# Causal mask moved from TensorE matmuls into a fused VectorE add, negate and minimum over the attention scores, with finer score semaphores

A Trainium2 kernel in raw Bass, reviewed for correctness before it was run.

## The reference

~~~python
import numpy as np
import jax
import jax.numpy as jnp
def _softmax(x, axis=-1):
    return jax.nn.softmax(x, axis=axis)
def _gelu(x):
    return jax.nn.gelu(x, approximate=True)
def _silu(x):
    return jax.nn.silu(x)
def _sigmoid(x):
    return jax.nn.sigmoid(x)
def _layernorm(x, axis=-1, eps=1e-05):
    m = jnp.mean(x, axis=axis, keepdims=True)
    v = jnp.var(x, axis=axis, keepdims=True)
    return (x - m) / jnp.sqrt(v + eps)
def _scatter_add(tgt, idx, src, axis=0):
    return tgt.at[idx].add(src)
def _segment_sum(src, seg, n):
    return jax.ops.segment_sum(src, seg, n)
kernel_name = 'mk_prb_d1_jaxref_r8_0a79ff'
def setup_inputs(seed: int=0):
    np.random.seed(seed)
    _w = jnp.asarray
    def _L0_attn_setup():
        import jax, jax.numpy as jnp
        import numpy as np
        D_MODEL = 128
        N_HEADS = 16
        D_HEAD = 64
        LAMBDA_INIT = 0.8
        key = jax.random.key(seed)
        ks = jax.random.split(key, 6)
        B, S = (2, 256)
        std = 0.02
        x = jax.random.normal(ks[0], (B, S, D_MODEL), dtype=jnp.float32)
        Wq = jax.random.normal(ks[1], (D_MODEL, 2 * N_HEADS * D_HEAD), dtype=jnp.float32) * std
        Wk = jax.random.normal(ks[2], (D_MODEL, 2 * N_HEADS * D_HEAD), dtype=jnp.float32) * std
        Wv = jax.random.normal(ks[3], (D_MODEL, 2 * N_HEADS * D_HEAD), dtype=jnp.float32) * std
        Wo = jax.random.normal(ks[4], (N_HEADS * D_HEAD, D_MODEL), dtype=jnp.float32) * std
        lq1 = jnp.zeros((D_HEAD,), dtype=jnp.float32)
        lk1 = jnp.zeros((D_HEAD,), dtype=jnp.float32)
        lq2 = jnp.zeros((D_HEAD,), dtype=jnp.float32)
        lk2 = jnp.zeros((D_HEAD,), dtype=jnp.float32)
        return {'x': x, 'Wq': Wq, 'Wk': Wk, 'Wv': Wv, 'Wo': Wo, 'lq1': lq1, 'lk1': lk1, 'lq2': lq2, 'lk2': lk2}
    _L0_attn_in = _L0_attn_setup()
    def _L0_ffn_setup():
        import jax, jax.numpy as jnp
        import numpy as np
        T, Z, D_DIM = (8, 256, 128)
        N_EXP, P_SLOT, H = (64, 32, 128)
        LN_EPS = 1e-05
        key = jax.random.key(seed)
        k = jax.random.split(key, 5)
        s = 0.02
        return {'x': jax.random.normal(k[0], (T, Z, D_DIM), dtype=jnp.float32), 'phi_w': jax.random.normal(k[1], (N_EXP * P_SLOT, D_DIM), dtype=jnp.float32) * s, 'phi_b': jax.random.normal(k[2], (N_EXP * P_SLOT,), dtype=jnp.float32) * s, 'expert_w': jax.random.normal(k[3], (N_EXP, D_DIM, H), dtype=jnp.float32) * s, 'expert_b': jax.random.normal(k[4], (N_EXP, H), dtype=jnp.float32) * s}
    _L0_ffn_in = _L0_ffn_setup()
    _d = {'L0_attn_x': _L0_attn_in['x'], 'L0_attn_Wq': _L0_attn_in['Wq'], 'L0_attn_Wk': _L0_attn_in['Wk'], 'L0_attn_Wv': _L0_attn_in['Wv'], 'L0_attn_Wo': _L0_attn_in['Wo'], 'L0_attn_lq1': _L0_attn_in['lq1'], 'L0_attn_lk1': _L0_attn_in['lk1'], 'L0_attn_lq2': _L0_attn_in['lq2'], 'L0_attn_lk2': _L0_attn_in['lk2'], 'L0_ffn_phi_w': _L0_ffn_in['phi_w'], 'L0_ffn_phi_b': _L0_ffn_in['phi_b'], 'L0_ffn_expert_w': _L0_ffn_in['expert_w'], 'L0_ffn_expert_b': _L0_ffn_in['expert_b']}
    _x0 = _d['L0_attn_x']
    _d['L0_attn_x'] = jax.random.normal(jax.random.fold_in(jax.random.key(seed), 1), (16, 256, 128), dtype=_x0.dtype)
    del _x0
    return _d
def reference(L0_attn_x, L0_attn_Wq, L0_attn_Wk, L0_attn_Wv, L0_attn_Wo, L0_attn_lq1, L0_attn_lk1, L0_attn_lq2, L0_attn_lk2, L0_ffn_phi_w, L0_ffn_phi_b, L0_ffn_expert_w, L0_ffn_expert_b):
    def _L0_attn_ref(x, Wq, Wk, Wv, Wo, lq1, lk1, lq2, lk2):
        import jax, jax.numpy as jnp
        import numpy as np
        D_MODEL = 128
        N_HEADS = 16
        D_HEAD = 64
        LAMBDA_INIT = 0.8
        B, S, D = x.shape
        h, dh = (N_HEADS, D_HEAD)
        q = (x @ Wq).reshape(B, S, 2, h, dh)
        k = (x @ Wk).reshape(B, S, 2, h, dh)
        v = (x @ Wv).reshape(B, S, 2, h, dh)
        q1, q2 = (q[:, :, 0], q[:, :, 1])
        k1, k2 = (k[:, :, 0], k[:, :, 1])
        v1, v2 = (v[:, :, 0], v[:, :, 1])
        scale = 1.0 / jnp.sqrt(jnp.asarray(dh, dtype=x.dtype))
        lam = jnp.exp(jnp.dot(lq1, lk1)) - jnp.exp(jnp.dot(lq2, lk2)) + LAMBDA_INIT
        causal = jnp.tril(jnp.ones((S, S), dtype=bool))
        neg_inf = jnp.asarray(-1e+30, dtype=x.dtype)
        s1 = jnp.einsum('bshd,bthd->bhst', q1, k1) * scale
        s2 = jnp.einsum('bshd,bthd->bhst', q2, k2) * scale
        s1 = jnp.where(causal, s1, neg_inf)
        s2 = jnp.where(causal, s2, neg_inf)
        a1 = jax.nn.softmax(s1, axis=-1)
        a2 = jax.nn.softmax(s2, axis=-1)
        o = jnp.einsum('bhst,bthd->bshd', a1, v1) - lam * jnp.einsum('bhst,bthd->bshd', a2, v2)
        o = o.reshape(B, S, h * dh) * (1.0 - LAMBDA_INIT)
        return o @ Wo
    def _L0_ffn_ref(x, phi_w, phi_b, expert_w, expert_b):
        import jax, jax.numpy as jnp
        import numpy as np
        T, Z, D_DIM = (8, 256, 128)
        N_EXP, P_SLOT, H = (64, 32, 128)
        LN_EPS = 1e-05
        t, z, d = x.shape
        n = expert_w.shape[0]
        p = phi_w.shape[0] // n
        logits = (jnp.einsum('tzd,ed->tze', x, phi_w) + phi_b).reshape(t, z, n, p)
        D = jax.nn.softmax(logits, axis=3)
        C = jax.nn.softmax(logits, axis=2)
        X_tilde = jnp.einsum('tznp,tzd->npd', D, x)
        X_tilde = jnp.clip(X_tilde, -33000.0, 65000.0)
        mu = jnp.mean(X_tilde, axis=-1, keepdims=True)
        var = jnp.mean(jnp.square(X_tilde - mu), axis=-1, keepdims=True)
        X_tilde = (X_tilde - mu) * jax.lax.rsqrt(var + LN_EPS)
        X_tilde = jnp.tanh(X_tilde)
        Y_tilde = jnp.einsum('npd,ndH->npH', X_tilde, expert_w) + expert_b[:, None, :]
        Y = jnp.einsum('tznp,npH->tzH', C, Y_tilde)
        return Y
    x = L0_attn_x
    xn = _layernorm(x, axis=-1)
    x = x + _L0_attn_ref(xn, L0_attn_Wq, L0_attn_Wk, L0_attn_Wv, L0_attn_Wo, L0_attn_lq1, L0_attn_lk1, L0_attn_lq2, L0_attn_lk2) + _L0_ffn_ref(xn, L0_ffn_phi_w, L0_ffn_phi_b, L0_ffn_expert_w, L0_ffn_expert_b)
    return x
_drawn_inputs = setup_inputs
def setup_inputs(seed=0):
    import zlib
    import numpy as np
    out = dict(_drawn_inputs(seed))
    spreads = {'L0_attn_lq1': (0.0, 2.0),
     'L0_attn_lk1': (0.0, 2.0),
     'L0_attn_lq2': (0.0, 0.8),
     'L0_attn_lk2': (0.0, 0.8)}
    factors = {'L0_attn_Wq': 8.0,
     'L0_attn_Wk': 8.0,
     'L0_attn_Wv': 8.0,
     'L0_attn_Wo': 8.0,
     'L0_ffn_phi_b': 64.0,
     'L0_ffn_phi_w': 8.0,
     'L0_ffn_expert_w': 8.0,
     'L0_ffn_expert_b': 55.394}
    for name, (base, spread) in spreads.items():
        noise = np.random.default_rng([zlib.crc32(name.encode()), seed]).standard_normal(out[name].shape)
        drawn = base * np.exp(spread * noise) if base else spread * noise
        out[name] = jnp.asarray(drawn.astype(out[name].dtype))
    for name, factor in factors.items():
        out[name] = (out[name] * factor).astype(out[name].dtype)
    return out
~~~

## The kernel before

This version passed the check below.

Parts that the change does not touch are left out, as marked.

~~~python
from contextlib import ExitStack
import numpy as np
import concourse.bass as bass
from concourse import mybir
from concourse.alu_op_type import AluOpType as ALU
F32 = mybir.dt.float32
F32R = mybir.dt.float32r
BF16 = mybir.dt.bfloat16
ACT = mybir.ActivationFunctionType
AX = mybir.AxisListType
P = 128
NB, S, D = 16, 256, 128
NT = NB * S
NTT = NT // P
DH = 64
NH = 16
NHH = 2 * NH
G = 4
NG = NHH // G
GV = G * DH
NPAIR = NB // 2
PT = 2 * S
NU = NG * NPAIR
NV = 2 * NU
NE, NP_, NS_ = 64, 32, 2048
NST = NS_ // P
BK = 512
EB = BK // NP_
LAMBDA_INIT = 0.8
OUT_SCALE = 1.0 - LAMBDA_INIT
SCORE_SCALE = DH ** -0.5
EPS = 1e-5
MASKED = -1e30
ITER = NTT
EW = NE // 8
def wait(eng, sem, value):
    if value > 0:
        eng.wait_ge(sem, value)
def live(i, n):
    return 0 <= i < n
def f32(ap):
    return ap.bitcast(F32)
def product3(pe, out, w_hi, w_lo, m_hi, m_lo, start=True, stop=True):
    pe.matmul(out, w_hi, m_hi, start=start, stop=False, skip_group_check=True)
    pe.matmul(out, w_hi, m_lo, start=False, stop=False, skip_group_check=True)
    return pe.matmul(out, w_lo, m_hi, start=False, stop=stop, skip_group_check=True)
def group_view(w, g):
    return w.rearrange("p (s k r e d) -> k e p s r d", s=2, r=2, e=2, d=DH)[g // 2, g % 2]
def load_projections(eng, env, g):
    raw = env["a_raw"][:].rearrange("p (n s r d) -> p n s r d", n=2, s=2, r=2)
    for n, name in enumerate(("wq", "wk")):
        eng.dma_start(raw[:, n], group_view(env[name], g)).then_inc(env["a_raw_in"], 16)
def load_values(eng, env, g):
    eng.dma_start(env["v_raw"][:].rearrange("p (s r d) -> p s r d", s=2, r=2),
                  group_view(env["wv"], g)).then_inc(env["v_raw_in"], 16)
# ... lines 56 to 59 left out
def value_halves(env):
    for n, scale in enumerate((OUT_SCALE, env["neg_lam"][:])):
        cols = slice(n * P, (n + 1) * P)
        yield scale, env["v_raw"][:, cols], [w[:, cols] for w in env["v_w"]]
def projections_high(nc, act, env, g):
    act.wait_ge(env["a_raw_in"], 32 * (g + 1))
# ... lines 66 to 70 left out
def values_high(nc, act, env, g):
    act.wait_ge(env["v_raw_in"], 16 * (g + 1))
    for scale, src, dst in value_halves(env):
        nc.scalar.activation(dst[0], src, ACT.Identity, scale=scale).then_inc(env["v_hi"], 1)
def values_low(nc, dve, env, g):
    for n, (scale, src, dst) in enumerate(value_halves(env)):
        dve.wait_ge(env["v_hi"], 2 * g + n + 1)
        nc.vector.scalar_tensor_tensor(out=dst[1], in0=src, scalar=scale, in1=f32(dst[0]), op0=ALU.mult,
                                       op1=ALU.subtract).then_inc(env["v_lo"], 1)
def output_high(nc, act, env, g):
# ... lines 81 to 86 left out
def setup_phase(nc, env):
    NBANK = 6
    with ExitStack() as ctx:
        def sb(name, shape, dt=F32):
            return ctx.enter_context(nc.sbuf_tensor(name, shape, dt))
        def sem(name):
            return ctx.enter_context(nc.semaphore(name))
# ... lines 94 to 106 left out
        ps = ctx.enter_context(nc.psum_tensor("ps_setup", [P, NBANK, BK], F32))
        x_loaded = [sem(f"x_loaded{c}") for c in range(4)]
        loaded = {n: sem("loaded_" + n) for n in ("phi", "l")}
        s_const = sem("s_const")
        job_done = sem("job_done")
        hi_out = sem("hi_out")
# ... lines 113 to 117 left out
        lam_exp = sem("lam_exp")
        ident, identb, mask = env["ident"], env["identb"], env["mask"]
        xT, phiT, x_sb, neg_lam = env["xT"], env["phiT"], env["xn"], env["neg_lam"]
        x_tiles = env["x"].rearrange("(t p) d -> p t d", p=P)
        QT = NTT // 4
        N_DVE = 5
        jobs = [("phi", i) for i in range(4)] + [("x", i) for i in range(8)]
        def parts(kind, i):
            return [t[:, i * BK:(i + 1) * BK] for t in (phiT if kind == "phi" else xT)]
        block = ctx.enter_context(nc.Block())
        @block.sync
        def _(sp):
            for c in (0, 2):
                sp.dma_start(x_sb[:, c * QT:(c + 1) * QT, :], x_tiles[:, c * QT:(c + 1) * QT, :]
                             ).then_inc(x_loaded[c], 16)
            for i, v in enumerate(("lq1", "lk1", "lq2", "lk2")):
                sp.dma_start(lqk[:, i, :], env[v].partition_broadcast(P)).then_inc(loaded["l"], 16)
            sp.dma_start(phi_w[:], env["phi_w"].rearrange("(t p) d -> p t d", p=P)).then_inc(loaded["phi"], 16)
            load_output(sp, env, 0)
            sp.dma_start(env["bias"][:], env["phi_b"].partition_broadcast(P)).then_inc(env["bias_in"], 16)
            for q in range(2):
                sp.wait_ge(hi_out, 4 + q + 1)
                sp.wait_ge(lo_out, 4 + q + 1)
                for h in range(2):
                    sp.dma_start(f32(env["xs"][q][h][:]), f32(xT[h][:, q * PT:(q + 1) * PT])
                                 ).then_inc(env["xs_in"][q], 16)
                if q == 0:
                    for h in range(2):
                        sp.dma_start(f32(env["fx"][h][:]), f32(xT[h][:, 0:P])).then_inc(env["fx_in"], 16)
        @block.gpsimd
        def _(pool):
            for t in (ident, identb):
                nc.gpsimd.memset(t[:], 0.0).then_inc(s_const, 1)
            nc.gpsimd.memset(mask[:], 0.0).then_inc(s_const, 1)
            pool.wait_ge(s_const, 3)
            for t in (ident, identb):
                nc.gpsimd.affine_select(out=t[:], in_=t[:], compare_op=ALU.not_equal, fill=1.0, base=0,
                                        pattern=[[-1, P]], channel_multiplier=1).then_inc(s_const, 1)
            nc.gpsimd.affine_select(out=mask[:], in_=mask[:], compare_op=ALU.is_ge, fill=MASKED, base=0,
                                    pattern=[[0, G], [-1, P]], channel_multiplier=1).then_inc(s_const, 1)
            nc.gpsimd.memset(env["o_acc"][:], 0.0)
            nc.gpsimd.memset(env["xt_acc"][:], 0.0)
        @block.scalar
        def _(act):
            for c in (1, 3):
                act.dma_start(x_sb[:, c * QT:(c + 1) * QT, :], x_tiles[:, c * QT:(c + 1) * QT, :]
                              ).then_inc(x_loaded[c], 16)
            load_projections(act, env, 0)
            load_values(act, env, 0)
            def take_hi(n):
                act.wait_ge(job_done, n + 1)
                nc.scalar.activation(parts(*jobs[n])[0], ps[:, n % NBANK, :], ACT.Copy).then_inc(hi_out, 1)
            act.wait_ge(ln_step, 1)
            nc.scalar.activation(root[:], var[:], ACT.Sqrt).then_inc(var_root, 1)
            act.wait_ge(lam_step, 2)
            nc.scalar.activation(lexp[:], ldot[:], ACT.Exp).then_inc(lam_exp, 1)
            for n in range(4):
                take_hi(n)
            projections_high(nc, act, env, 0)
            act.wait_ge(ln_step, 7)
            for t in range(4 * N_DVE, NTT):
                ins = nc.scalar.activation(x_sb[:, t, :], x_sb[:, t, :], ACT.Identity, bias=shift[:, t:t + 1],
                                           scale=rstd[:, t:t + 1])
                if t % 4 == 3:
                    ins.then_inc(xn_act, 1)
# ... lines 183 to 188 left out
        def _(dve):
# ... lines 190 to 198 left out
            dve.drain()
            nc.vector.tensor_scalar(var[:], mv[:, :, 1], EPS, None, ALU.add).then_inc(ln_step, 1)
            dve.wait_ge(loaded["l"], 64)
            nc.vector.tensor_tensor(lprod[:], lqk[:, 0:4:2, :], lqk[:, 1:4:2, :], ALU.mult).then_inc(lam_step, 1)
            dve.wait_ge(lam_step, 1)
            nc.vector.tensor_reduce(ldot[:], lprod[:], AX.X, ALU.add).then_inc(lam_step, 1)
            dve.wait_ge(var_root, 1)
            nc.vector.reciprocal(quot[:], root[:]).then_inc(ln_step, 1)
            dve.wait_ge(ln_step, 2)
            nc.vector.tensor_tensor(quot[:], quot[:], var[:], ALU.mult).then_inc(ln_step, 1)
            dve.wait_ge(ln_step, 3)
            nc.vector.tensor_tensor(quot[:], quot[:], root[:], ALU.add).then_inc(ln_step, 1)
            dve.wait_ge(ln_step, 4)
            nc.vector.tensor_scalar(quot[:], quot[:], 0.5, None, ALU.mult).then_inc(ln_step, 1)
# ... lines 213 to 231 left out
            dve.wait_ge(lam_step, 3)
            nc.vector.tensor_scalar(neg_lam[:], lam[:], LAMBDA_INIT, -OUT_SCALE, ALU.add, ALU.mult).then_inc(lam_step, 1)
            for n in range(4, len(jobs)):
                take_lo(n)
# ... lines 236 to 238 left out
        def _(pe):
            pe.wait_ge(s_const, 6)
            for n, (kind, i) in enumerate(jobs):
                if n >= NBANK:
                    pe.wait_ge(hi_out, n - NBANK + 1)
# ... lines 244 to 246 left out
                if kind == "x":
                    if i < N_DVE:
                        pe.wait_ge(xn_dve, i + 1)
                    else:
                        pe.wait_ge(xn_act, i - N_DVE + 1)
                for j in range(4):
                    src = phi_w if kind == "phi" else x_sb
                    mm = pe.transpose(ps[:, n % NBANK, j * P:(j + 1) * P], src[:, 4 * i + j, :], ident[:])
                mm.then_inc(job_done, 1)
def main_phase(nc, env):
    with ExitStack() as ctx:
        def sb(name, shape, dt=F32):
            return ctx.enter_context(nc.sbuf_tensor(name, shape, dt))
        def psum(name, banks):
            return ctx.enter_context(nc.psum_tensor(name, [P, banks, BK], F32))
        def sem(name):
            return ctx.enter_context(nc.semaphore(name))
# ... lines 264 to 301 left out
        NQ = NST // 4
        NDVE = NST // 2
        LAST = NTT - 1
        BANKS = (dict(v0=0, v1=1, wo=0, lg=1, xt=0),
# ... lines 306 to 309 left out
        SB = (1, 2, 0)
# ... lines 311 to 323 left out
        x_sb, xs, a_w, v_w, wo_w = env["xn"], env["xs"], env["a_w"], env["v_w"], env["wo_w"]
        fx, bias, c_dram = env["fx"], env["bias"], env["c_dram"]
        PER = NPAIR // 2
        block = ctx.enter_context(nc.Block())
# ... lines 328 to 332 left out
        def _(sp):
            def load_xs(unit, q, pair):
                if not live(unit, NU):
                    return
                wait(sp, v_mm, 2 * (unit - 1))
                for h in range(2):
# ... lines 339 to 396 left out
        def _(pe):
            last_use = {}
            def take_bank(b, by, count):
                if b in last_use:
                    wait(pe, *last_use[b])
                last_use[b] = (by, count)
                return ps_tu[:, b, :]
            def transposes(v, q, k):
                if k == 0:
                    pe.wait_ge(norm_done, v + 1)
                n = 3 * v + k
                bank = ps_t[:, (q + k) % 2, :]
                wait(pe, t_out, n - 1)
                for i in range(4):
                    if k == 2:
                        src = e1[q][:, slot_of(i), P:S]
                    elif i % 2 == 0:
                        src = e0[q][:, 2 * k + i // 2, :]
                    else:
                        src = e1[q][:, slot_of(2 * k + i // 2), 0:P]
                    mm = pe.transpose(bank[:, i * P:(i + 1) * P], src, ident[:])
                mm.then_inc(t_mm, 1)
            def scores(v, j, unit):
                b, q = j % 2, (j // 2) % 2
                if b == 0:
                    pe.wait_ge(qk_dve, 2 * (unit + 1))
                    pe.wait_ge(qk_act, 2 * (unit + 1))
                for n, k in enumerate(SB):
                    wait(pe, exp_done, 3 * (v - 1) + n + 1)
                    heads = G if k == 0 else 2
                    masked = ps_s[:, k, :].rearrange("p (h t) -> p h t", h=heads)
                    if k > 0:
                        masked = masked[:, :, P:S]
                    pe.matmul(masked, identb[:], mask[:, 0:heads, :], start=True, stop=False, skip_group_check=True)
                def head(i, tile):
                    rows, c0 = slice((i % 2) * DH, (i % 2 + 1) * DH), b * S
                    queries = qk[q][rows, i // 2, c0 + tile * P:c0 + (tile + 1) * P]
                    keys = qk[q][rows, 2 + i // 2, c0:c0 + (tile + 1) * P]
                    if tile == 0:
                        out = ps_s[:, 0, i * P:(i + 1) * P]
                    else:
                        out = ps_s[:, 1 + i % 2, (i // 2) * S:(i // 2 + 1) * S]
                    return pe.matmul(out, queries, keys, start=False, stop=True, skip_group_check=True)
                head(0, 1)
                head(1, 0)
                head(3, 0).then_inc(odd_half, 1)
                head(2, 1).then_inc(s_mm[1], 1)
                head(1, 1)
                head(3, 1).then_inc(s_mm[2], 1)
                pe.wait_ge(odd_half, v + 1)
                head(0, 0)
                head(2, 0).then_inc(s_mm[0], 1)
            def logits(t, j):
                pe.wait_ge(fx_in, 32 * (t + 1))
                out = take_bank(BANKS[j]["lg"], lg_out, 4 * t + j + 1)
                product3(pe, out, fx[0][:], fx[1][:], phiT[0][:, j * BK:(j + 1) * BK],
                         phiT[1][:, j * BK:(j + 1) * BK]).then_inc(lg_mm, 1)
            def dispatch(t, j):
                if j == 0:
                    pe.wait_ge(fxn_in, 16 * (t + 1))
                pe.wait_ge(d_norm, 4 * t + j + 1)
                out = take_bank(xt_bank(t, j), xt_out, 4 * t + j + 1)
                pe.matmul(out, fxn[:], bank_of(disp, t, j), start=True, stop=True).then_inc(xt_mm, 1)
            def output(v, j, unit):
                b, q = j % 2, (j // 2) % 2
                if b == 0:
                    pe.wait_ge(v_out, 2 * (unit + 1))
                    wait(pe, o_lo, unit)
                pe.wait_ge(t_out, 3 * (v + 1))
                for part in range(3):
                    for i in range(G) if part == 2 else (2 * part, 2 * part + 1):
                        rows, cols = slice((i % 2) * DH, (i % 2 + 1) * DH), slice(i * DH, (i + 1) * DH)
                        if part < 2:
                            mm = pe.matmul(ps_o[rows, 0, b * S:(b + 1) * S], v_sb[q][:, 2 * b, cols],
                                           pT[:, part, (i % 2) * S:(i % 2 + 1) * S],
                                           start=(b == 0 and part == 0), stop=False, skip_group_check=True)
                        else:
                            mm = pe.matmul(ps_o[rows, 0, b * S + P:(b + 1) * S], v_sb[q][:, 2 * b + 1, cols],
                                           pT[:, 2, i * P:(i + 1) * P], start=False, stop=(i >= G - 2),
                                           skip_group_check=True)
                mm.then_inc(av_mm, 1)
            def project(unit, q, g, i, b):
                if i == 0:
                    pe.wait_ge(env["a_hi"], g + 1)
                    pe.wait_ge(env["a_lo"], g + 1)
                    pe.wait_ge(xs_in[q], 32 * (unit // 2 + 1))
                out = take_bank(b, qk_dve if i < 2 else qk_act, 2 * unit + i % 2 + 1)
                product3(pe, out, a_w[0][:, i * P:(i + 1) * P], a_w[1][:, i * P:(i + 1) * P],
                         xs[q][0][:], xs[q][1][:]).then_inc(qk_mm, 1)
# ... lines 486 to 501 left out
            def step(it, j, g, kk):
# ... lines 503 to 508 left out
                if j % 2 == 1:
                    def qk_part(i):
                        if live(unit + 1, NU):
                            project(unit + 1, (j // 2 + 1) % 2, g + 1 if (kk, j) == (PER - 1, 3) else g, i, use[f"p{i}"])
                    turn(0)
                    qk_part(0)
# ... lines 515 to 518 left out
                    qk_part(3)
                else:
                    turn(0)
                    if live(unit, NU):
# ... lines 523 to 527 left out
                    if live(unit - 2, NU) and v != NV + 2:
                        times_wo(unit - 2, g - 1 if kk == 0 else g, use["wo"])
                if live(v, NV):
                    scores(v, j, unit)
# ... lines 532 to 556 left out
            for c in range(NQ):
                pe.wait_ge(xh_out, c + 1)
                for t in range(4 * c, 4 * c + 4):
                    for r in range(4):
                        e = 4 * t + r
                        mm = pe.matmul(free_banks[c][NP_ * r:NP_ * (r + 1), (t % 4) * P:(t % 4 + 1) * P],
                                       xhT[:, t * P + NP_ * r:t * P + NP_ * (r + 1)],
                                       expert_weights(env, e, 1)[:, 0, :], start=True, stop=True,
                                       skip_group_check=True)
                mm.then_inc(y_mm, 1)
        @block.scalar
        def _(act):
            def transposed_out(v, q, k):
                if live(v, NV):
                    act.wait_ge(t_mm, 3 * v + k + 1)
                    wait(act, av_mm, v)
                    nc.scalar.activation(pT[:, k, :], ps_t[:, (q + k) % 2, :], ACT.Copy).then_inc(t_out, 1)
            def softmax_exp(v, j):
                q = j % 2
                wait(act, t_mm, 3 * (v - 1))
                wait(act, inv_done, v - 1)
                for n, k in enumerate(SB):
                    act.wait_ge(max_done, 3 * v + n + 1)
                    heads, width = (G, P) if k == 0 else (2, S)
                    for i in range(heads):
                        h = i if k == 0 else 2 * (k - 1) + i
                        c = h if k == 0 else G + h
                        dst = e0[q][:, h, :] if k == 0 else e1[q][:, h, :]
                        ins = nc.scalar.activation(dst, ps_s[:, k, i * width:(i + 1) * width], ACT.Exp,
                                                   bias=neg_max[:, q, c:c + 1], accum_out=total[:, q, c:c + 1])
                    ins.then_inc(exp_done, 1)
            def take_v(unit, j, half):
                if live(unit, NU):
                    act.wait_ge(v_mm, 2 * unit + half + 1)
                    wait(act, av_mm, 2 * (unit - 1))
                    nc.scalar.activation(v_sb[(j // 2) % 2][:, 2 * half:2 * half + 2, :],
                                         ps_tu[:, BANKS[j][f"v{half}"], :].rearrange("p (t n) -> p t n", t=2),
                                         ACT.Copy).then_inc(v_out, 1)
            def take_keys(unit, q, i, b):
                act.wait_ge(qk_mm, G * unit + i + 1)
                nc.scalar.activation(qk[q][:, i, :], ps_tu[:, b, :], ACT.Copy).then_inc(qk_act, 1)
            def step(it, j, g, kk):
                v = 4 * it + j
                unit = 2 * it + j // 2
                if j % 2 == 0:
                    if live(unit - 2, NU):
                        act.wait_ge(av_mm, 2 * (unit - 1))
                        wait(act, wo_mm, unit - 2)
                        nc.scalar.activation(o_t[0][:], ps_o[:, 0, :], ACT.Copy).then_inc(o_hi, 1)
                    transposed_out(v - 2, j % 2, 0)
                    take_v(unit, j, 0)
                    transposed_out(v - 2, j % 2, 1)
                    take_v(unit, j, 1)
                    transposed_out(v - 2, j % 2, 2)
                else:
                    for k in range(3):
                        transposed_out(v - 2, j % 2, k)
# ... lines 614 to 646 left out
            for c in range(NQ):
                part = xslot[:, 4 * c:4 * c + 4, :]
                if 4 * c < NDVE:
                    act.wait_ge(xhat, c + 1)
                    nc.scalar.activation(part, part, ACT.Tanh).then_inc(th, 1)
                else:
                    for t in range(4 * c, 4 * c + 4):
                        ins = nc.scalar.activation(xslot[:, t, :], xslot[:, t, :], ACT.Tanh, bias=shift[:, t:t + 1],
                                                   scale=rstd[:, t:t + 1])
                    ins.then_inc(th, 1)
            for c in range(NQ):
                act.wait_ge(xh_mm, c + 1)
                nc.scalar.activation(xhT[:, c * BK:(c + 1) * BK], free_banks[c], ACT.Copy).then_inc(xh_out, 1)
            for c in range(NQ):
                act.wait_ge(y_out, c + 1)
                part = slice(4 * c, 4 * c + 4)
                nc.scalar.activation(env["y_t"][0][:, part, :], env["eb"][:, part, :], ACT.Copy).then_inc(y_hi, 1)
        @block.vector
        def _(dve):
            def bank_max(v, j):
                q = j % 2
                for n, k in enumerate(SB):
                    dve.wait_ge(s_mm[k], v + 1)
                    if n == 0:
                        wait(dve, exp_done, 3 * (v - 1))
                    heads = G if k == 0 else 2
                    c = 0 if k == 0 else G + 2 * (k - 1)
                    nc.vector.tensor_reduce(neg_max[:, q, c:c + heads],
                                            ps_s[:, k, :].rearrange("p (h t) -> p h t", h=heads),
                                            AX.X, ALU.max, negate=True).then_inc(max_done, 1)
            def take_queries(unit, q, i, b):
                dve.wait_ge(qk_mm, G * unit + i + 1)
                nc.vector.tensor_scalar(qk[q][:, i, :], ps_tu[:, b, :], SCORE_SCALE, None, ALU.mult
                                        ).then_inc(qk_dve, 1)
            def next_queries(it, j, i):
                unit = 2 * it + j // 2 + 1
                if live(unit, NU):
                    take_queries(unit, (j // 2 + 1) % 2, i, BANKS[j][f"p{i}"])
            def take_slots(t, j):
                if live(t, NTT):
                    dve.wait_ge(xt_mm, 4 * t + j + 1)
                    wait(dve, xt_out, 4 * (t - 1) + j + 1)
                    acc = xt_acc[:, j * BK:(j + 1) * BK]
                    nc.vector.tensor_tensor(acc, ps_tu[:, xt_bank(t, j), :], acc, ALU.add).then_inc(xt_out, 1)
            def inverse(v, q):
                if live(v, NV):
                    dve.wait_ge(exp_done, 3 * v + 3)
                    wait(dve, norm_done, v - 1)
                    nc.vector.reciprocal(inv[:, q, :], total[:, q, :]).then_inc(inv_done, 1)
            def take_logits(t, j):
                if t == 0 and j == 0:
                    dve.wait_ge(bias_in, 16)
                dve.wait_ge(lg_mm, 4 * t + j + 1)
                if t >= 2:
                    dve.wait_ge(c_bank, 3 * (t - 2) + max(j, 1))
                    dve.wait_ge(c_stored[t % 2][j], 16 * (t // 2))
                nc.vector.tensor_tensor(bank_of(logit, t, j), ps_tu[:, BANKS[j]["lg"], :],
                                        bias[:, j * BK:(j + 1) * BK], ALU.add).then_inc(lg_out, 1)
            def group_max(t, j):
                n = 4 * t + j
                dve.wait_ge(lg_out, n + 1)
                wait(dve, d_sub, n - 3)
                nc.vector.tensor_reduce(gmax[:, j, :], by_expert(bank_of(logit, t, j)), AX.X,
                                        ALU.max).then_inc(g_done, 1)
            def slot_max(t, j):
                if live(t, NTT) and j > 0:
                    wait(dve, m_bank, 3 * t + j - 1)
                    wait(dve, m_done, t)
                    before = bank_of(logit, t, 0) if j == 1 else m_run[:]
                    nc.vector.tensor_tensor(m_run[:], before, bank_of(logit, t, j), ALU.max).then_inc(m_bank, 1)
            def slot_max_end(t):
                if live(t, NTT):
                    dve.wait_ge(m_bank, 3 * (t + 1))
                    wait(dve, m_done, t)
                    nc.vector.tensor_reduce(m_all[:, t % 2 * NP_:(t % 2 + 1) * NP_],
                                            m_run[:].rearrange("p (e s) -> p s e", s=NP_), AX.X,
                                            ALU.max).then_inc(m_done, 1)
            def dispatch_sum(t, j):
                if live(t, NTT):
                    dve.wait_ge(d_exp, 4 * t + j + 1)
                    nc.vector.tensor_reduce(dsum[:, j, :], by_expert(bank_of(disp, t, j)), AX.X,
                                            ALU.add).then_inc(d_sum, 1)
            def dispatch_inverse(t, j):
                if live(t, NTT):
# ... lines 731 to 734 left out
            def slot_sum(t):
                if live(t, NTT):
                    dve.wait_ge(c_bank, 3 * (t + 1))
                    wait(dve, c_sum, t)
                    nc.vector.tensor_reduce(c_all[:, t * NP_:(t + 1) * NP_],
                                            by_expert(c_run[:]).rearrange("p e s -> p s e"), AX.X,
                                            ALU.add).then_inc(c_sum, 1)
            def slot_inverse(t):
                if live(t, NTT):
                    dve.wait_ge(c_sum, t + 1)
                    part = c_all[:, t * NP_:(t + 1) * NP_]
                    nc.vector.reciprocal(part, part).then_inc(c_inv, 1)
            def take_wo(unit, b):
                dve.wait_ge(wo_mm, unit + 1)
                wait(dve, wo_out, unit)
                o = o_acc[:, (unit % NPAIR) * PT:(unit % NPAIR + 1) * PT]
                nc.vector.tensor_tensor(o, ps_tu[:, b, :], o, ALU.add).then_inc(wo_out, 1)
            def step(it, j, g, kk):
                v = 4 * it + j
                unit = 2 * it + j // 2
                inverse(v - 1, (j + 1) % 2)
                if j % 2 == 1:
# ... lines 757 to 763 left out
                    if live(g, NG) and (kk, j) == (0, 3) and g > 0:
                        output_low(nc, dve, env, g)
                else:
                    if live(unit - 2, NU):
                        dve.wait_ge(o_hi, unit - 1)
# ... lines 769 to 795 left out
            for c in range(NQ):
                dve.wait_ge(xt_out, 4 * LAST + c + 1)
                part = xt_acc[:, c * BK:(c + 1) * BK]
                nc.vector.tensor_scalar(part, part, -33000.0, 65000.0, ALU.max, ALU.min).then_inc(clip_done, 1)
            for t in range(NST):
                if t % 4 == 0:
# ... lines 802 to 806 left out
            dve.drain()
            nc.vector.tensor_scalar(var[:], mv[:, :, 1], EPS, None, ALU.add).then_inc(ln2, 1)
            dve.wait_ge(root_done, 1)
            nc.vector.reciprocal(quot[:], root[:]).then_inc(ln2, 1)
            dve.wait_ge(ln2, 2)
            nc.vector.tensor_tensor(quot[:], quot[:], var[:], ALU.mult).then_inc(ln2, 1)
            dve.wait_ge(ln2, 3)
            nc.vector.tensor_tensor(quot[:], quot[:], root[:], ALU.add).then_inc(ln2, 1)
            dve.wait_ge(ln2, 4)
            nc.vector.tensor_scalar(quot[:], quot[:], 0.5, None, ALU.mult).then_inc(ln2, 1)
# ... lines 817 to 826 left out
            for j in range(1, 4):
                dve.wait_ge(c_exp, 4 * LAST + j + 1)
                wait(dve, c_bank, 3 * LAST + j - 1)
                so_far = bank_of(logit, LAST, 0) if j == 1 else c_run[:]
                nc.vector.tensor_tensor(c_run[:], so_far, bank_of(logit, LAST, j), ALU.add).then_inc(c_bank, 1)
            slot_sum(LAST)
            dve.wait_ge(env["eb_in"], 64)
            eb, y_t = env["eb"], env["y_t"]
            for c in range(NQ + 1):
                if c < NQ:
                    dve.wait_ge(y_mm, c + 1)
                    part = slice(4 * c, 4 * c + 4)
                    nc.vector.tensor_tensor(eb[:, part, :], free_banks[c].rearrange("p (t h) -> p t h", t=4),
                                            eb[:, part, :], ALU.add).then_inc(y_out, 1)
                if c > 0:
                    dve.wait_ge(y_hi, c)
# ... lines 843 to 846 left out
        def _(pool):
            def step(it, j, g, kk):
# ... lines 849 to 863 left out
                def add_banks():
                    t, jj = back(it, j, 7)
                    if live(t, LAST) and jj > 0:
# ... lines 867 to 869 left out
                        so_far = bank_of(logit, t, 0) if jj == 1 else c_run[:]
                        nc.gpsimd.tensor_tensor(c_run[:], so_far, bank_of(logit, t, jj), ALU.add).then_inc(c_bank, 1)
                if it < ITER:
                    add_banks()
# ... lines 874 to 907 left out
def combine_phase(nc, env):
    with ExitStack() as ctx:
        def sb(name, shape, dt=F32):
            return ctx.enter_context(nc.sbuf_tensor(name, shape, dt))
        def psum(name, banks):
            return ctx.enter_context(nc.psum_tensor(name, [P, banks, BK], F32))
        def sem(name):
            return ctx.enter_context(nc.semaphore(name))
        RL = 5
        R = 6
        LAG = 4
        NC = NST * NPAIR
# ... lines 920 to 931 left out
        NB_ = len(c_back)
        x_pair = env["x"].rearrange("(n t p) d -> n p t d", p=P, t=4)
        out_pair = env["out"].rearrange("(n t p) d -> n p t d", p=P, t=4)
        NG_ = 4 * NPAIR
# ... lines 936 to 941 left out
        def _(sp):
# ... lines 943 to 958 left out
            for q in range(2):
                sp.wait_ge(stored[q], 16 * NPAIR // 2)
        @block.gpsimd
        def _(pool):
            for c in range(2, NG_):
                pool.wait_ge(c_back_in[c % NB_], 16 * (c // NB_ + 1))
                for i in range(3 if shares(c) else 4):
                    ins = normalise(nc.gpsimd, env, c, i)
                ins.then_inc(by_pool, 1)
        @block.tensor
# ... lines 969 to 1007 left out
        def _(dve):
            def add_x(p):
# ... lines 1010 to 1012 left out
                nc.vector.tensor_tensor(res[:, p % 2], ps_f[:, 0, :].rearrange("p (t d) -> p t d", t=4),
                                        xres[:, p % 2], ALU.add).then_inc(res_done, 1)
            def finish(p):
                dve.wait_ge(y_mm, NST * (p + 1))
                wait(dve, f_mm, p)
                nc.vector.tensor_tensor(fin[:], ps_y[:, p % 2, :], o_acc[:, p * PT:(p + 1) * PT],
                                        ALU.add).then_inc(fin_done, 1)
            for n in range(NC):
                p, st = divmod(n, NST)
# ... lines 1022 to 1028 left out
                                        ALU.subtract).then_inc(c_low, 1)
                if st == LAG + 2 and p > 0:
                    finish(p - 1)
                if st == 11 and p > 0:
                    add_x(p - 1)
            finish(NPAIR - 1)
            add_x(NPAIR - 1)
def shared_buffers(nc, ctx, env):
    def sb(name, shape, dt=F32):
        return ctx.enter_context(nc.sbuf_tensor(name, shape, dt))
    env["xs"] = [[sb(f"xs{q}{h}", [P, PT], F32R) for h in range(2)] for q in range(2)]
    env["a_raw"] = sb("a_raw", [P, G * P])
    env["v_raw"] = sb("v_raw", [P, GV])
    env["wo_raw"] = sb("wo_raw", [P, D])
    env["a_w"] = [sb(f"a_w{h}", [P, G * P], F32R) for h in range(2)]
    env["v_w"] = [sb(f"v_w{h}", [P, GV], F32R) for h in range(2)]
    env["wo_w"] = [sb(f"wo_w{h}", [P, D], F32R) for h in range(2)]
    env["fx"] = [sb(f"fx{h}", [P, P], F32R) for h in range(2)]
    env["bias"] = sb("bias", [P, NS_])
    env["neg_lam"] = sb("neg_lam", [P, 1])
    env["identb"] = sb("identb", [P, P], BF16)
    env["mask"] = sb("mask", [P, G, P], BF16)
    env["m_all"] = sb("m_all", [P, 2 * NP_])
def build(nc, x, wq, wk, wv, wo, lq1, lk1, lq2, lk2, phi_w, phi_b, expert_w, expert_b, out):
    with ExitStack() as ctx:
        def sb(name, shape, dt=F32):
            return ctx.enter_context(nc.sbuf_tensor(name, shape, dt))
        env = dict(x=x.rearrange("b s d -> (b s) d"), wq=wq, wk=wk, wv=wv, wo=wo, lq1=lq1, lk1=lk1, lq2=lq2, lk2=lk2,
                   phi_w=phi_w, phi_b=phi_b, expert_w=expert_w, expert_b=expert_b,
                   out=out.rearrange("b s d -> (b s) d"))
        def sem(name):
            return ctx.enter_context(nc.semaphore(name))
        for name in ("a_raw_in", "v_raw_in", "wo_raw_in", "a_hi", "a_lo", "v_hi", "v_lo", "wo_hi", "wo_lo", "fx_in",
                     "bias_in"):
            env[name] = sem(name)
        env["xs_in"] = [sem("xs_in0"), sem("xs_in1")]
        env["c_dram"] = nc.dram_tensor("c_scratch", [NTT, 4, P, BK], F32, kind="Internal").ap()
        env["ident"] = sb("ident", [P, P])
        xn = env["xn"] = sb("xn", [P, NTT, D])
        xT = env["xT"] = [sb(f"xT{h}", [P, NT], F32R) for h in range(2)]
        phiT = env["phiT"] = [sb(f"phiT{h}", [P, NS_], F32R) for h in range(2)]
        logit = env["logit"] = sb("logit", [P, 2 * NS_])
        disp = env["disp"] = sb("disp", [P, 2 * NS_])
# ... lines 1072 to 1089 left out
_INS = ["L0_attn_x", "L0_attn_Wq", "L0_attn_Wk", "L0_attn_Wv", "L0_attn_Wo", "L0_attn_lq1", "L0_attn_lk1",
        "L0_attn_lq2", "L0_attn_lk2", "L0_ffn_phi_w", "L0_ffn_phi_b", "L0_ffn_expert_w", "L0_ffn_expert_b"]
def kernel(**inputs):
    import concourse.bacc as bacc
    from concourse.bass_utils import run_bass_kernel_spmd as run
    nc = bacc.Bacc("TRN2", target_bir_lowering=False, num_devices=1)
    arrays, args = {}, []
    for name in _INS:
        a = np.ascontiguousarray(inputs[name])
        arrays[f"in_{name}"] = a
        args.append(nc.dram_tensor(f"in_{name}", a.shape, mybir.dt.from_np(a.dtype), kind="ExternalInput").ap())
    out = nc.dram_tensor("out_dram", (NB, S, D), F32, kind="ExternalOutput").ap()
    build(nc, *args, out)
    r = run(nc, [arrays], core_ids=[0])
    return r.results[0]["out_dram"]
~~~

## The change

The three mask matmuls per attention step are removed from TensorE. VectorE now adds the causal mask to each head's scores in PSUM, negates them in place, and takes the running minimum as the negated row maximum in the same instruction. ScalarE then computes `Exp` with `scale=-1.0` and that minimum as bias, and it follows VectorE head by head through `max_done`. The first score matmul of each bank now carries the start flag, and TensorE waits for each bank only just before it needs it.

~~~diff
--- before.py
+++ after.py
@@ -30,8 +30,9 @@
 OUT_SCALE = 1.0 - LAMBDA_INIT
 SCORE_SCALE = DH ** -0.5
 EPS = 1e-5
 MASKED = -1e30
+HIGHEST = 3e38
 ITER = NTT
 EW = NE // 8
 def wait(eng, sem, value):
     if value > 0:
@@ -152,10 +153,10 @@
             pool.wait_ge(s_const, 3)
             for t in (ident, identb):
                 nc.gpsimd.affine_select(out=t[:], in_=t[:], compare_op=ALU.not_equal, fill=1.0, base=0,
                                         pattern=[[-1, P]], channel_multiplier=1).then_inc(s_const, 1)
-            nc.gpsimd.affine_select(out=mask[:], in_=mask[:], compare_op=ALU.is_ge, fill=MASKED, base=0,
-                                    pattern=[[0, G], [-1, P]], channel_multiplier=1).then_inc(s_const, 1)
+            nc.gpsimd.affine_select(out=mask[:, P:S], in_=mask[:, P:S], compare_op=ALU.is_ge, fill=MASKED, base=0,
+                                    pattern=[[-1, P]], channel_multiplier=1).then_inc(s_const, 1)
             nc.gpsimd.memset(env["o_acc"][:], 0.0)
             nc.gpsimd.memset(env["xt_acc"][:], 0.0)
         @block.scalar
         def _(act):
@@ -420,28 +421,27 @@
                 b, q = j % 2, (j // 2) % 2
                 if b == 0:
                     pe.wait_ge(qk_dve, 2 * (unit + 1))
                     pe.wait_ge(qk_act, 2 * (unit + 1))
-                for n, k in enumerate(SB):
-                    wait(pe, exp_done, 3 * (v - 1) + n + 1)
-                    heads = G if k == 0 else 2
-                    masked = ps_s[:, k, :].rearrange("p (h t) -> p h t", h=heads)
-                    if k > 0:
-                        masked = masked[:, :, P:S]
-                    pe.matmul(masked, identb[:], mask[:, 0:heads, :], start=True, stop=False, skip_group_check=True)
                 def head(i, tile):
                     rows, c0 = slice((i % 2) * DH, (i % 2 + 1) * DH), b * S
                     queries = qk[q][rows, i // 2, c0 + tile * P:c0 + (tile + 1) * P]
                     keys = qk[q][rows, 2 + i // 2, c0:c0 + (tile + 1) * P]
                     if tile == 0:
                         out = ps_s[:, 0, i * P:(i + 1) * P]
                     else:
                         out = ps_s[:, 1 + i % 2, (i // 2) * S:(i // 2 + 1) * S]
-                    return pe.matmul(out, queries, keys, start=False, stop=True, skip_group_check=True)
+                    return pe.matmul(out, queries, keys, start=(i, tile) in ((0, 1), (1, 0), (1, 1)), stop=True,
+                                     skip_group_check=True)
+                def free(k):
+                    wait(pe, exp_done, 3 * (v - 1) + SB.index(k) + 1)
+                free(1)
                 head(0, 1)
+                free(0)
                 head(1, 0)
                 head(3, 0).then_inc(odd_half, 1)
                 head(2, 1).then_inc(s_mm[1], 1)
+                free(2)
                 head(1, 1)
                 head(3, 1).then_inc(s_mm[2], 1)
                 pe.wait_ge(odd_half, v + 1)
                 head(0, 0)
@@ -574,17 +574,19 @@
             def softmax_exp(v, j):
                 q = j % 2
                 wait(act, t_mm, 3 * (v - 1))
                 wait(act, inv_done, v - 1)
+                done = 2 * G * v
                 for n, k in enumerate(SB):
-                    act.wait_ge(max_done, 3 * v + n + 1)
                     heads, width = (G, P) if k == 0 else (2, S)
                     for i in range(heads):
+                        done += 1
+                        act.wait_ge(max_done, done)
                         h = i if k == 0 else 2 * (k - 1) + i
                         c = h if k == 0 else G + h
                         dst = e0[q][:, h, :] if k == 0 else e1[q][:, h, :]
                         ins = nc.scalar.activation(dst, ps_s[:, k, i * width:(i + 1) * width], ACT.Exp,
-                                                   bias=neg_max[:, q, c:c + 1], accum_out=total[:, q, c:c + 1])
+                                                   bias=neg_max[:, q, c:c + 1], scale=-1.0, accum_out=total[:, q, c:c + 1])
                     ins.then_inc(exp_done, 1)
             def take_v(unit, j, half):
                 if live(unit, NU):
                     act.wait_ge(v_mm, 2 * unit + half + 1)
@@ -668,13 +670,15 @@
                 for n, k in enumerate(SB):
                     dve.wait_ge(s_mm[k], v + 1)
                     if n == 0:
                         wait(dve, exp_done, 3 * (v - 1))
-                    heads = G if k == 0 else 2
+                    heads, width, here = (G, P, mask[:, P:S]) if k == 0 else (2, S, mask[:])
                     c = 0 if k == 0 else G + 2 * (k - 1)
-                    nc.vector.tensor_reduce(neg_max[:, q, c:c + heads],
-                                            ps_s[:, k, :].rearrange("p (h t) -> p h t", h=heads),
-                                            AX.X, ALU.max, negate=True).then_inc(max_done, 1)
+                    for i in range(heads):
+                        part = ps_s[:, k, i * width:(i + 1) * width]
+                        nc.vector.tensor_tensor_reduce(out=part, in0=part, in1=here, scale=-1.0, scalar=HIGHEST,
+                                                       op0=ALU.add, op1=ALU.min, accum_out=neg_max[:, q, c + i:c + i + 1]
+                                                       ).then_inc(max_done, 1)
             def take_queries(unit, q, i, b):
                 dve.wait_ge(qk_mm, G * unit + i + 1)
                 nc.vector.tensor_scalar(qk[q][:, i, :], ps_tu[:, b, :], SCORE_SCALE, None, ALU.mult
                                         ).then_inc(qk_dve, 1)
@@ -1046,9 +1050,9 @@
     env["fx"] = [sb(f"fx{h}", [P, P], F32R) for h in range(2)]
     env["bias"] = sb("bias", [P, NS_])
     env["neg_lam"] = sb("neg_lam", [P, 1])
     env["identb"] = sb("identb", [P, P], BF16)
-    env["mask"] = sb("mask", [P, G, P], BF16)
+    env["mask"] = sb("mask", [P, S], BF16)
     env["m_all"] = sb("m_all", [P, 2 * NP_])
 def build(nc, x, wq, wk, wv, wo, lq1, lk1, lq2, lk2, phi_w, phi_b, expert_w, expert_b, out):
     with ExitStack() as ctx:
         def sb(name, shape, dt=F32):
~~~

## The check

The check is the build for the chip, then a run in the instruction-level simulator with its race detector on. The run must end, and the outputs must be finite and agree with the reference within bounds. The ways it can end:

A. it passes
B. a data race: two accesses to the same memory (SBUF, PSUM or DRAM) that nothing orders, a PSUM bank conflict among them
C. a semaphore race: a wait that different increments can meet, or an increment or clear that is not ordered with a wait and can change what the wait sees
D. deadlock or hang: instructions wait on each other for ever, whether the build finds the cycle, the simulator stops, or the run times out
E. NaN or inf turns up in an output or on the way
F. wrong values: finite, but they differ from the reference by more than the check allows
G. a read of memory that was never written or still holds another tile's data, or an access out of bounds
H. the build refuses the kernel: no space, an operand or instruction that the hardware rules do not allow, or a check of the builder such as low-precision accumulation
I. the chip stops the program with an error

## The review, before the run

**Mask contents.** `mask` is now `[P, S]`: all zero after the memset, then `affine_select` on `mask[:, P:S]` keeps p >= t. Tile 0 uses `mask[:, P:S]` (width 128) and tile 1 uses `mask[:]` (width 256). Both are right. `s_const` still totals 6. VectorE reads the mask only in the next block. That boundary already orders `o_acc` and `xt_acc`, whose Pool memsets carry no increment. Safe.

**Start flags.** The first matmul issued in bank 1 is head(0,1), in bank 0 head(1,0), and in bank 2 head(1,1). Exactly these three have start=True, and each covers 128 partitions. The start clears the written-bits of the whole bank, so the later heads with start=False overwrite their own columns. `output` already relied on this for b == 1. Safe.

**Row tiles on TensorE.** Bank 1 receives only rows 0–63 and bank 2 only rows 64–127. Bank 0 receives both, and `pe.wait_ge(odd_half, v + 1)` still separates them. Safe.

**Bank reuse by TensorE.** free(1), free(0) and free(2) wait for 3(v-1)+1, +3 and +2. Each stands before the first write of its bank. The VectorE write precedes the exp through `max_done`, and the exp precedes TensorE through `exp_done`. No cycle arises: the exps of v-1 need the scores of v-1 and work of earlier steps, nothing of the scores of v. At v = 0 all three values are at most 0 and are skipped.

**Counts.** VectorE increments `max_done` 2 + 2 + 4 = 8 times per v. ScalarE starts from `done = 2 * G * v` = 8v and walks the same SB order. The last value is 128 × 8 = 1024, which matches. `neg_max[:, q]` is rewritten only after `exp_done` reaches 3(v-1), when v-2 is finished.

**Operands and numerics.** One input is in PSUM and one in SBUF, and the output is fp32 in PSUM, which is allowed. With out = -(s+mask), the minimum is -max, and exp(-out - max) is the intended softmax term. Masked entries become +1e30, stay below 3e38, and give exp = 0. This depends on `scale` applying to the sum and on `scalar` seeding the minimum; the signature suggests both.

**Least trusted: VectorE and ScalarE inside one `ps_s` bank.** Previously one `tensor_reduce` covered the bank and ScalarE waited for it, so the two engines never shared a bank. Now the wait is inside the head loop: `done += 1` and `act.wait_ge(max_done, done)`.

Take v = 0, k = 1. VectorE finishes columns 0–255 and `max_done` becomes 1. ScalarE is released to read `ps_s[:, 1, 0:256]`. VectorE goes straight on to read and write `ps_s[:, 1, 256:512]`, on the same 128 partitions. Nothing orders that exp against this second instruction: ScalarE waits for 1, while the second instruction raises the count to 2. VectorE waits for no exp of the current v.

A 256-column VectorE pass from PSUM costs about (120+256)/0.96 ≈ 390 ns, so overlap is expected. It recurs in bank 2, and in bank 0 with its four heads.

The columns are disjoint, so no byte is raced. But a bank is 512 fp32 columns and both heads lie in one. The Trainium skill's page "PSUM — Partial Sum Buffer" says that two engines on the same bank and quadrant at once collide even at disjoint columns, reads included. Hardware does not arbitrate; colliding reads return wrong data. A detector that tracks PSUM by bank reports ScalarE's read against VectorE's next write at the first step. Waiting for the bank's last head before its first exp would close it.

The remaining doubts are whether the detector works by bank for this engine pair, and how the fused reduction is defined and built.

Chances: A 24%, B 60%, C 1%, D 1%, E 2%, F 4%, G 1%, H 6%, I 1%.

Forecast: B

## The result

The version failed with a data race.

~~~text
PsumBankConflict: PSUM bank conflict (core 0): Activation READ(ps_s) and the earlier DVE WRITE(ps_s) both use PSUM bank 3, partitions 0-31, and nothing orders them: the earlier instruction is DVE instruction #116 and engine Activation is only synchronized with DVE instructions through #115. Two engines may not access one 2048-byte PSUM bank within the same 32-partition quadrant at the same time, reads included and whether or not their bytes overlap (here partitions 0-127 on DVE and 0-127 on Activation): the bank is one single-ported RAM per partition and the hardware does not arbitrate. On trn2 the NEFF runs to completion and NRT reports TRAINIUM_NC_ERROR_TYPE_PSUM_COLLISION (NRT_EXEC_COMPLETED_WITH_ERR, code 1004), a colliding read can return corrupted data and a colliding Activation or DVE write is mostly dropped; measured for every pairing of a PE write, an Activation read or write and a DVE read or write in one block, clean across quadrants and across banks. Order the two with a semaphore wait, or put them on different banks. (neuron-cc's scheduler fences such pairs, in a pass concourse does not run; Tile serializes the accesses to each PSUM bank.)
Prior Instruction I-14874 : DVE TENSOR_TENSOR_REDUCE_ADD_MIN out=[dt.float32@ps_s_set+768:[[1536, 128], [1, 256]], dt.float32@neg_max_set+5:[[16, 128], [1, 1]]] in=[dt.float32@ps_s_set+768:[[1536, 128], [1, 256]], dt.bfloat16@mask_set:[[256, 128], [1, 256]], 300000000000000000000000000000000000000, -1] isa_opcode=174 verify=True op_name=TENSOR_TENSOR_REDUCE_ADD_MIN rd1_en=True subdim=0 shape=CustomDveShape.TTSS imm2=0.0 row=1 perf_max=0 stateful=False 
Current Instruction I-9978 : ACT Activation wait:S[max_done]>=1 out=[dt.float32@e10_set:[[1024, 128], [1, 256]], dt.float32@total_set+4:[[16, 128], [1, 1]]] in=[dt.float32@ps_s_set+512:[[1536, 128], [1, 256]], dt.float32@neg_max_set+4:[[16, 128], [1, 1]], -1, 0] func=ActivationFunctionType.Exp 
~~~

## The repair

A later version passed the same check. Against the failing version:

~~~diff
--- before.py
+++ after.py
@@ -427,19 +427,19 @@
                     queries = qk[q][rows, i // 2, c0 + tile * P:c0 + (tile + 1) * P]
                     keys = qk[q][rows, 2 + i // 2, c0:c0 + (tile + 1) * P]
                     if tile == 0:
                         out = ps_s[:, 0, i * P:(i + 1) * P]
                     else:
                         out = ps_s[:, 1 + i % 2, (i // 2) * S:(i // 2 + 1) * S]
                     return pe.matmul(out, queries, keys, start=(i, tile) in ((0, 1), (1, 0), (1, 1)), stop=True,
                                      skip_group_check=True)
                 def free(k):
-                    wait(pe, exp_done, 3 * (v - 1) + SB.index(k) + 1)
+                    wait(pe, max_done, 2 * G * (v - 1) + (2, 4, 8)[SB.index(k)])
                 free(1)
                 head(0, 1)
                 free(0)
                 head(1, 0)
                 head(3, 0).then_inc(odd_half, 1)
                 head(2, 1).then_inc(s_mm[1], 1)
                 free(2)
                 head(1, 1)
                 head(3, 1).then_inc(s_mm[2], 1)
@@ -571,26 +571,25 @@
                     act.wait_ge(t_mm, 3 * v + k + 1)
                     wait(act, av_mm, v)
                     nc.scalar.activation(pT[:, k, :], ps_t[:, (q + k) % 2, :], ACT.Copy).then_inc(t_out, 1)
             def softmax_exp(v, j):
                 q = j % 2
                 wait(act, t_mm, 3 * (v - 1))
                 wait(act, inv_done, v - 1)
                 done = 2 * G * v
                 for n, k in enumerate(SB):
-                    heads, width = (G, P) if k == 0 else (2, S)
-                    for i in range(heads):
+                    for i in range(G if k == 0 else 2):
                         done += 1
                         act.wait_ge(max_done, done)
                         h = i if k == 0 else 2 * (k - 1) + i
                         c = h if k == 0 else G + h
                         dst = e0[q][:, h, :] if k == 0 else e1[q][:, h, :]
-                        ins = nc.scalar.activation(dst, ps_s[:, k, i * width:(i + 1) * width], ACT.Exp,
+                        ins = nc.scalar.activation(dst, dst, ACT.Exp,
                                                    bias=neg_max[:, q, c:c + 1], scale=-1.0, accum_out=total[:, q, c:c + 1])
                     ins.then_inc(exp_done, 1)
             def take_v(unit, j, half):
                 if live(unit, NU):
                     act.wait_ge(v_mm, 2 * unit + half + 1)
                     wait(act, av_mm, 2 * (unit - 1))
                     nc.scalar.activation(v_sb[(j // 2) % 2][:, 2 * half:2 * half + 2, :],
                                          ps_tu[:, BANKS[j][f"v{half}"], :].rearrange("p (t n) -> p t n", t=2),
                                          ACT.Copy).then_inc(v_out, 1)
@@ -669,19 +668,20 @@
                 q = j % 2
                 for n, k in enumerate(SB):
                     dve.wait_ge(s_mm[k], v + 1)
                     if n == 0:
                         wait(dve, exp_done, 3 * (v - 1))
                     heads, width, here = (G, P, mask[:, P:S]) if k == 0 else (2, S, mask[:])
                     c = 0 if k == 0 else G + 2 * (k - 1)
                     for i in range(heads):
                         part = ps_s[:, k, i * width:(i + 1) * width]
-                        nc.vector.tensor_tensor_reduce(out=part, in0=part, in1=here, scale=-1.0, scalar=HIGHEST,
+                        dst = e0[q][:, i, :] if k == 0 else e1[q][:, 2 * (k - 1) + i, :]
+                        nc.vector.tensor_tensor_reduce(out=dst, in0=part, in1=here, scale=-1.0, scalar=HIGHEST,
                                                        op0=ALU.add, op1=ALU.min, accum_out=neg_max[:, q, c + i:c + i + 1]
                                                        ).then_inc(max_done, 1)
             def take_queries(unit, q, i, b):
                 dve.wait_ge(qk_mm, G * unit + i + 1)
                 nc.vector.tensor_scalar(qk[q][:, i, :], ps_tu[:, b, :], SCORE_SCALE, None, ALU.mult
                                         ).then_inc(qk_dve, 1)
             def next_queries(it, j, i):
                 unit = 2 * it + j // 2 + 1
                 if live(unit, NU):
~~~

## Which parts matter

Each of these was run through the same check:

- only the part of the repair at lines 436 to 436 (from `wait(pe, exp_done, 3 * (v - 1) + SB.index(k) + 1)`) of the failing version: failed with a data race, as before
- only the part of the repair at lines 587 to 587 (from `ins = nc.scalar.activation(dst, ps_s[:, k, i * width:(i + 1) * width],`) of the failing version: read memory that it had not written, or went out of bounds ("RuntimeError: Attempt to read data for sbuf tensor e10 (id: 58) accessed memory that's uninitialized")
- only the part of the repair at lines 678 to 678 (from `nc.vector.tensor_tensor_reduce(out=part, in0=part, in1=here, scale=-1.`) of the failing version: failed with a data race ("PsumBankConflict: PSUM bank conflict (core 0): Activation READ(ps_s) and the earlier DVE READ(ps_s) both use PSUM bank 3, partitions 0-31, and nothing orders them: the earlier instruction is DVE instruction #116 and engine Activation is only synchronized with DVE instructions through #115. Two engines may not access one 2048-byte PSUM bank within the same 32-partition quadrant at the same time, reads included and whether or not their bytes overlap (here partitions 0-127 on DVE and 0-127 on Activation): the bank is one single-ported RAM per partition and ")
- the repair without its part at lines 436 to 436 (from `wait(pe, exp_done, 3 * (v - 1) + SB.index(k) + 1)`) of the failing version: passed the check
- the repair without its part at lines 580 to 581 (from `heads, width = (G, P) if k == 0 else (2, S)`) of the failing version: passed the check
- the repair without its part at lines 678 to 678 (from `nc.vector.tensor_tensor_reduce(out=part, in0=part, in1=here, scale=-1.`) of the failing version: read memory that it had not written, or went out of bounds ("RuntimeError: Attempt to read data for sbuf tensor e10 (id: 58) accessed memory that's uninitialized")

## Why

The fault is the pairing of a per-head wait on ScalarE with a per-head pass on VectorE while both work in `ps_s`. VectorE's loop `for i in range(heads):` issues one `tensor_tensor_reduce` per head. Each reads and writes `ps_s[:, k, i * width:(i + 1) * width]` and increments `max_done` once. ScalarE's loop does `done += 1`, `act.wait_ge(max_done, done)`, then an `Exp` that reads the same slice.

The message can be counted out:

- `wait:S[max_done]>=1` means `done` is 1, so v = 0, and the first bank of `SB = (1, 2, 0)` is k = 1 with i = 0.
- The `Exp` input is at `ps_s_set+512`, 256 wide. That is bank 1 of `ps_s`, columns 0–255, with bias at `neg_max_set+4`.
- The VectorE output is at `ps_s_set+768`, 256 wide. That is the same bank, columns 256–511, with its minimum at `neg_max_set+5`, so it is head i = 1 of the same v and k.

A wait for 1 orders the `Exp` after the first reduction only. The second reduction raises the count to 2, which this `Exp` does not wait for. VectorE waits for no `Exp` of the current v. The tool says the same: Activation is synchronized "through #115" and the other party is "#116". No byte overlaps, but both accesses cover partitions 0–127 of one 2048-byte bank, which the tool names bank 3.

Before the change, one `tensor_reduce` covered the bank and ScalarE waited for it. The finer split created the overlap.

The cure has two halves. VectorE writes the negated, masked scores to SBUF (`out=dst`, with `dst` taken from `e0` or `e1`), and ScalarE runs `nc.scalar.activation(dst, dst, ACT.Exp,` there. The `Exp` then does not touch `ps_s`, so per-head pipelining can stay. This removes the conflict itself; it does not merely quiet the report.

The runs show that neither half suffices alone:

- With only the VectorE part, ScalarE still reads `ps_s`. The detector reports Activation READ against DVE READ in the same bank.
- With only the ScalarE part, `Exp` reads `e10`, which nothing wrote.
- The repair without the VectorE part fails in that same way.

Two parts are not needed for the cure. The repair without the change in `free(k)` passed. Each `Exp` follows its `max_done` wait, so the old `exp_done` wait implies that VectorE has finished with the bank; it only holds TensorE longer. The new counts `(2, 4, 8)` are the running totals of 2 + 2 + 4 in SB order. They free a bank as soon as VectorE has read it, which is sound only once ScalarE's `Exp` has left `ps_s`. That change alone left the race as before. Dropping the unused `width` on ScalarE is tidying, and the repair without it passed.

A smaller change would be to wait for the last head of bank k before its first `Exp`: counts 8v + 2, 8v + 4 and 8v + 8. It should order the pair but gives up the overlap within a bank (not run).

The evidence does not settle which later trips would also have been reported, since the run stopped at the first. VectorE now writes `e0` and `e1`, and its printed waits do not include the `t_mm` wait that ScalarE has. What orders those writes after the earlier reads is not fully visible in the printed lines; the passing run is the evidence for it. The two essential halves without both other parts were not run.

## On a chip

Yes, wherever the two instructions overlap in time, which the code does nothing to prevent. The Trainium skill's page "PSUM — Partial Sum Buffer" reports that ScalarE and VectorE on one bank and quadrant collide on trn2 even at disjoint columns: the run ends with status 1004, colliding reads mostly return wrong data and colliding writes are mostly dropped. The tool message says the same. The page adds that a write colliding only with a read landed intact, which is the case of VectorE's write against ScalarE's read here, so the reads are what is at risk. This kernel itself was not shown running on a chip.

## The review in hindsight

The review was right in letter and in place. The deciding step was to put numbers on one trip: "ScalarE waits for 1, while the second instruction raises the count to 2." It named v = 0, k = 1, the read of columns 0–255 and the write of columns 256–511. The tool's offsets `+512` and `+768` and its `wait:S[max_done]>=1` match this exactly.

The second deciding step was not to stop at "The columns are disjoint, so no byte is raced", but to apply the bank rule to the pair.

It left open whether the detector works by bank for these two engines and how the fused reduction is defined. The failing run answered the first. The passing repair, which keeps `scale=-1.0`, `scalar=HIGHEST` and both ALU operations, bears out its reading of the second. Its estimate of about 390 ns was not needed: the report rests on missing order, not on timing. Its own remedy, waiting for the bank's last head, was not run.

## What to carry to other kernels

When one instruction that covers a whole PSUM bank is split into pieces so that a consumer on another engine can start early, check whether the producer is still in that bank while the consumer reads. Disjoint columns do not help, and two reads conflict as well, as the run with only the VectorE part showed. Two ways to part the pair are to let the consumer wait for the last piece in the bank (not run here), or to have the producer move each piece to SBUF and the consumer work there (the repair). With either, check what orders the next writes to the bank and to the new buffer after their earlier reads. When both sides move to a new buffer, change them together: one side alone left the conflict or read unwritten memory.
